# A change to a kernel

A Trainium2 kernel in Tile for eight cores. Each change is traced through the code before it is run; then its result is given, and at the end why.

## The inputs

From the reference program:

~~~python
kernel_name = 'mk_xattn_ffn_d1_seqx_r4_84ec20'
~~~

The reference program's inputs, by name, type and shape, before any split over the cores:

~~~text
x: bfloat16 [32, 112, 512]
ctx_2048: bfloat16 [32, 375, 512]
mask_BxSxS2_ff0: bfloat16 [32, 112, 375]
L0_xattn_wq: bfloat16 [512, 512]
L0_xattn_bq: bfloat16 [512]
L0_xattn_wk: bfloat16 [512, 512]
L0_xattn_bk: bfloat16 [512]
L0_xattn_wv: bfloat16 [512, 512]
L0_xattn_bv: bfloat16 [512]
L0_xattn_wo: bfloat16 [512, 512]
L0_xattn_bo: bfloat16 [512]
L0_ffn_gate_up_proj: bfloat16 [8, 704, 512]
L0_ffn_down_proj: bfloat16 [8, 512, 352]
L0_ffn_router_w: bfloat16 [8, 512]
~~~

## The kernel

This version passes the check below.

~~~python
import contextlib
import numpy as np
from concourse import mybir
import concourse.bass as bass
from concourse.masks import make_identity
from concourse.libnrt import logical_to_physical_core_id, get_dma_mask_from_physical, PhysicalAddress
BF = mybir.dt.bfloat16
F16 = mybir.dt.float16
F32 = mybir.dt.float32
I32 = mybir.dt.int32
AF = mybir.ActivationFunctionType
OP = mybir.AluOpType
AX = mybir.AxisListType
ET = mybir.EngineType
NB, N, C, L, H, D = 4, 112, 512, 375, 16, 32
E, HID = 8, 352
LP = 384
LC = [128, 128, 119]
MAGIC = 1536.0
ISD = float(np.float32(1.0 / np.sqrt(D)))
SHIFT = 36.0
SUM_LO, SUM_HI = 1e-26, 1e35
MASK_HI, MASK_LO, MASK_OFF = 4.0, -80.0, -1000.0
FORCE_SLOW = False
def input_shard_spec():
    A = ("core_a", "core_b", "hbm")
    return {"x": (A, None, None), "ctx_2048": (A, None, None), "mask_BxSxS2_ff0": (A, None, None)}
def kernel(tc, ins, outs):
    nc = tc.nc
    out = outs[0]
    x, ctx, mask = ins["x"], ins["ctx_2048"], ins["mask_BxSxS2_ff0"]
    W = {k: ins["L0_xattn_" + k] for k in ("wq", "wk", "wv", "wo", "bq", "bk", "bv", "bo")}
    gup, dp, rw = ins["L0_ffn_gate_up_proj"], ins["L0_ffn_down_proj"], ins["L0_ffn_router_w"]
    outr = out.rearrange("(r b) n c -> r b n c", b=NB)
    pieces = [(0, 2), (2, 3), (3, 4)]
    gath = [nc.dram_tensor(f"gath{b0}", [8, b1 - b0, N, C], BF) for b0, b1 in pieces]
    with contextlib.ExitStack() as st:
        cst = st.enter_context(tc.sbuf_pool(name="cst", bufs=1))
        psM = st.enter_context(tc.psum_pool(name="psM", bufs=2))
        psT = st.enter_context(tc.psum_pool(name="psT", bufs=2))
        sb = st.enter_context(tc.sbuf_pool(name="att", bufs=1))
        gT = cst.tile([128, E, 4, 2 * HID], BF, name="gT")
        dT = cst.tile([128, E, 3, C], BF, name="dT")
        x1 = cst.tile([N, NB, C], F32, name="x1")
        hT = cst.tile([128, 4, NB * N], BF, name="hT")
        cwT = cst.tile([E, NB * N], BF, name="cwT")
        identb = cst.tile([128, 128], BF, name="identb")
        identh = cst.tile([128, 128], F16, name="identh")
        identf = cst.tile([128, 128], F32, name="identf")
        onesf = cst.tile([128, 128], F32, name="onesf")
        sp = contextlib.ExitStack()
        pr = sp.enter_context(tc.sbuf_pool(name="prep", bufs=1))
        xn = sb.tile([N, NB, C], BF, name="xn")
        ofa = sb.tile([128, NB * C], F32, name="ofa")
        wo_n = ofa[:, :2 * C].bitcast(BF).rearrange("p (j c) -> p j c", j=4)
        wo_q = ofa[:, 2 * C:].bitcast(F16).rearrange("p (j c) -> p j c", j=4)
        wn = {"wq": pr.tile([128, 4, C], BF, name="n_wq"), "wo": wo_n}
        wT = {k: sb.tile([128, 4, C], BF, name="T_" + k) for k in ("wk", "wv", "wo")}
        wT["wq"] = pr.tile([128, 4, C], BF, name="T_wq")
        cTs = sb.tile([128, NB, 4, LP], BF, name="cT")
        cT = [cTs[:, b] for b in range(NB)]
        cO = [0, 0, 0, LP - L]
        ctxf = ctx.rearrange("b l c -> (b l) c")
        mk = sb.tile([N, NB, LP], BF, name="mk")
        pb = pr.tile([128, 2, 4], BF, name="pb")
        bvb = sb.tile([128, C], BF, name="bvb")
        bob = sb.tile([128, C], BF, name="bob")
        rwn = sb.tile([E, C], BF, name="rwn")
        nc.gpsimd.memset(mk[:, :, L:], 0.0)
        make_identity(nc, identb[:])
        nc.sync.dma_start(out=xn[:], in_=x.rearrange("b n c -> n b c"))
        nc.scalar.dma_start(out=wn["wq"][:], in_=W["wq"].rearrange("(j p) c -> p j c", p=128))
        def load_ctx(b):
            nc.sync.dma_start_transpose(out=cT[b], in_=ctxf[b * L - cO[b]:b * L - cO[b] + LP])
        nc.sync.dma_start_transpose(out=wT["wk"][:], in_=W["wk"][:, :])
        load_ctx(0)
        nc.sync.dma_start_transpose(out=wT["wv"][:], in_=W["wv"][:, :])
        load_ctx(1)
        nc.sync.dma_start(out=wn["wo"], in_=W["wo"].rearrange("(j p) c -> p j c", p=128))
        nc.sync.dma_start(out=mk[:, :, :L], in_=mask.rearrange("b n l -> n b l"))
        load_ctx(2)
        load_ctx(3)
        for e in range(E):
            nc.sync.dma_start_transpose(out=gT[:, e], in_=gup[e])
            nc.sync.dma_start_transpose(out=dT[:, e, 0:2], in_=dp[e, :, 0:256])
            nc.sync.dma_start_transpose(out=dT[:, e, 2:3], in_=dp[e, :, 224:352])
        nc.gpsimd.dma_start(out=pb[:, 0], in_=W["bq"].rearrange("(j p) -> p j", p=128))
        nc.gpsimd.dma_start(out=pb[:, 1], in_=W["bk"].rearrange("(j p) -> p j", p=128))
        nc.gpsimd.dma_start(out=rwn[:], in_=rw[:, :])
        nc.gpsimd.dma_start(out=bob[:], in_=W["bo"][:].partition_broadcast(128))
        nc.gpsimd.dma_start(out=bvb[:], in_=W["bv"][:].partition_broadcast(128))
        nc.vector.tensor_copy(out=identh[:], in_=identb[:])
        nc.vector.tensor_copy(out=identf[:], in_=identb[:])
        nc.gpsimd.memset(onesf[:], 1.0)
        consts = cst.tile([128, 4], F32, name="consts")
        nc.gpsimd.memset(consts[:, 0:1], -SHIFT)
        nc.gpsimd.memset(consts[:, 1:2], -MAGIC)
        nc.gpsimd.memset(consts[:, 2:3], float(np.e))
        nc.gpsimd.memset(consts[:, 3:4], MAGIC)
        mhalf = cst.tile([128, 4], F32, name="mhalf")
        nc.gpsimd.memset(mhalf[:], -0.5)
        okone = cst.tile([128, 1], BF, name="okone")
        nc.gpsimd.memset(okone[:], 1.0)
        iot = cst.tile([128, E], F32, name="iot")
        for e in range(E):
            nc.gpsimd.memset(iot[:, e:e + 1], float(e))
        kT = sb.tile([128, NB, 4, LP], BF, name="kT")
        V = sb.tile([128, 3, NB * H, D + 1], BF, name="V")
        qT = sb.tile([128, NB, 4, N], BF, name="qT")
        for b in range(NB):
            nc.gpsimd.memset(kT[:, b, :, L:], 0.0)
        for k in range(3):
            nc.gpsimd.memset(V[:, k, :, D:], 1.0)
        rsum = sb.tile([N, NB, H], F32, name="rsum")
        def quant_scales(pool, am, rows, ncol, tag):
            s = pool.tile([128, ncol], F32, name="s_" + tag)
            inv = pool.tile([128, ncol], F32, name="i_" + tag)
            nc.vector.tensor_scalar(out=s[:rows], in0=am, scalar1=1.0 / 127.0, scalar2=1e-8, op0=OP.mult, op1=OP.max)
            nc.vector.reciprocal(out=inv[:rows], in_=s[:rows])
            return s, inv
        T = dict(PE=0.0, ACT=0.0, DVE=0.0, POOL=0.0)
        R = {}
        taken = dict(mm=0, tr=0, S=0, gu=0)
        depth = dict(mm=2, tr=2, S=2, gu=3)
        streams = []
        HOP = 0.2
        def slot(kind):
            return f"{kind}.{taken[kind] % depth[kind]}"
        def take(kind):
            t = slot(kind)
            taken[kind] += 1
            R.pop(t, None)
            return t
        def use(eng, us, *made):
            T[eng] += us
            for t in made:
                R[t] = T[eng] + HOP
        def reset():
            top = max(T.values())
            for e in T:
                T[e] = top
            for kind in depth:
                for i in range(depth[kind]):
                    R[f"{kind}.{i}"] = 0.0
        def begins(want):
            eng, deps = want
            t = T[eng]
            for d in deps:
                d = d() if callable(d) else slot(d) if d in depth else d
                if d not in R:
                    return None
                t = max(t, R[d])
            return t
        def step(stream):
            eng, t = stream[1][0], begins(stream[1])
            T[eng] = t
            stream[1] = next(stream[2], None)
            if stream[1] is None:
                streams.remove(stream)
        def start(pri, task):
            want = next(task, None)
            if want is not None:
                streams.append([pri, want, task])
                streams.sort(key=lambda x: x[0])
        def run_all():
            while streams:
                able = [(begins(x[1]), x) for x in streams]
                able = [x for x in able if x[0] is not None]
                first = min(x[0] for x in able)
                step(next(x for t, x in able if t <= first + 0.25))
        def tick():
            again = True
            while again:
                again = False
                for x in list(streams):
                    t = begins(x[1])
                    if t is not None and t <= T["PE"] + 0.15:
                        step(x)
                        again = True
        def mm_tile():
            return psM.tile([128, C], F32, name="mm")
        def fold_max(src, rows, op1, op2, dst, tag):
            f1 = pr.tile([128, 4, 256], BF, name="f1")
            f2 = pr.tile([128, 4, 128], BF, name="f2")
            nc.vector.tensor_tensor(out=f1[:rows], in0=src[:rows, :, :256], in1=src[:rows, :, 256:], op=op1)
            nc.vector.tensor_tensor(out=f2[:rows], in0=f1[:rows, :, :128], in1=f1[:rows, :, 128:], op=op2)
            nc.vector.tensor_reduce(out=dst, in_=f2[:rows], axis=AX.X, op=op2)
        sw, inv_w, qh_w = {}, {}, {}
        def w_absmax(k):
            f = pr.tile([128, 4, C], BF, name="wf")
            nc.scalar.activation(out=f[:], in_=wn[k][:], func=AF.Abs)
            return f
        def w_scales(k, f):
            am = sb.tile([128, 4], F32, name="am_" + k)
            fold_max(f, 128, OP.max, OP.max, am[:], k)
            sw[k], inv_w[k] = quant_scales(sb, am[:], 128, 4, k)
        def w_quant(k, js, on_act=True):
            if k not in qh_w:
                qh_w[k] = pr.tile([128, 4, C], F16, name="qh")
            for j in js:
                if on_act:
                    nc.scalar.activation(out=qh_w[k][:, j], in_=wn[k][:, j], func=AF.Identity, bias=consts[:, 3:4], scale=inv_w[k][:, j:j + 1])
                else:
                    nc.vector.tensor_scalar(out=qh_w[k][:, j], in0=wn[k][:, j], scalar1=inv_w[k][:, j:j + 1], scalar2=MAGIC, op0=OP.mult, op1=OP.add)
        def w_transpose(k, ch):
            t = psT.tile([128, 2, C], F16, name="tr")
            for cj in range(2):
                for oj in range(4):
                    nc.tensor.transpose(t[:, cj, oj * 128:(oj + 1) * 128], qh_w[k][:, oj, (2 * ch + cj) * 128:(2 * ch + cj + 1) * 128], identh[:])
            nc.scalar.activation(out=wT[k][:, 2 * ch:2 * ch + 2], in_=t[:], func=AF.Identity, bias=consts[:, 1:2])
        def projK(b, o):
            p, t = mm_tile(), f"k{b}.{o}"
            free = take("mm")
            for k in range(4):
                nc.tensor.matmul(p[:, :L], lhsT=wT["wk"][:, k, o * 128:(o + 1) * 128], rhs=cT[b][:, k, cO[b]:cO[b] + L], start=(k == 0), stop=(k == 3))
            use("PE", 0.77, t)
            eng = "DVE" if b and T["DVE"] + 0.3 < T["ACT"] else "ACT"
            yield eng, [t]
            if eng == "DVE":
                nc.vector.tensor_scalar(out=kT[:, b, o, :L], in0=p[:, :L], scalar1=biasf[:, 1, o:o + 1], scalar2=None, op0=OP.add)
            else:
                nc.scalar.activation(out=kT[:, b, o, :L], in_=p[:, :L], func=AF.Identity, bias=biasf[:, 1, o:o + 1])
            use(eng, 0.5, free, f"K{b}.{o}")
        def projV(b, k):
            p, t = mm_tile(), f"v{b}.{k}"
            free = take("mm")
            for kk in range(4):
                nc.tensor.matmul(p[:LC[k]], lhsT=cT[b][:, kk, cO[b] + k * 128:cO[b] + k * 128 + LC[k]], rhs=wT["wv"][:, kk], start=(kk == 0), stop=(kk == 3))
            pv3 = p[:LC[k]].rearrange("p (h d) -> p h d", d=D)
            use("PE", 1.05, t)
            yield "DVE", [t]
            nc.vector.tensor_tensor(out=V[:LC[k], k, b * H:(b + 1) * H, :D], in0=pv3, in1=bvb[:LC[k]].rearrange("p (h d) -> p h d", d=D), op=OP.add)
            use("DVE", 0.6, free, f"V{b}.{k}")
        ms = contextlib.ExitStack()
        ms.enter_context(tc.manual_schedule(engines={ET.PE, ET.Activation, ET.DVE, ET.Pool, ET.SP}))
        biasf = sb.tile([128, 2, 4], F32, name="biasf")
        nc.gpsimd.tensor_scalar(out=biasf[:, 1], in0=pb[:, 1], scalar1=1.0, scalar2=None, op0=OP.mult)
        nc.gpsimd.tensor_scalar(out=biasf[:, 0], in0=pb[:, 0], scalar1=ISD, scalar2=None, op0=OP.mult)
        wf = w_absmax("wq")
        st6 = pr.tile([N, NB, 6], F32, name="st6")
        mv = sb.tile([N, NB, 2], F32, name="mv")
        for b in range(NB):
            nc.vector.bn_stats(out=st6[:, b], in_=xn[:, b])
        for b in range(NB):
            nc.vector.bn_aggr(out=mv[:, b], in_=st6[:, b])
        rstd = pr.tile([N, NB], F32, name="rstd")
        nc.vector.tensor_scalar(out=rstd[:], in0=mv[:, :, 1], scalar1=1e-5, scalar2=None, op0=OP.add)
        nc.gpsimd.tensor_tensor(out=rstd[:], in0=rstd[:], in1=mhalf[:N], op=OP.pow)
        w_scales("wq", wf)
        mx = pr.tile([N, 2, NB], F32, name="mx")
        fold_max(xn, N, OP.max, OP.max, mx[:, 0], "a")
        fold_max(xn, N, OP.min, OP.min, mx[:, 1], "b")
        a2 = pr.tile([N, 2, NB], F32, name="a2")
        nc.vector.tensor_tensor(out=a2[:, 0], in0=mx[:, 0], in1=mv[:, :, 0], op=OP.subtract)
        nc.vector.tensor_tensor(out=a2[:, 1], in0=mv[:, :, 0], in1=mx[:, 1], op=OP.subtract)
        aa = pr.tile([N, NB], F32, name="aa")
        nc.vector.tensor_tensor(out=aa[:], in0=a2[:, 0], in1=a2[:, 1], op=OP.max)
        nc.vector.tensor_tensor(out=aa[:], in0=aa[:], in1=rstd[:], op=OP.mult)
        sx, ivx = quant_scales(sb, aa[:], N, NB, "x")
        nc.vector.tensor_tensor(out=ivx[:N], in0=ivx[:N], in1=rstd[:], op=OP.mult)
        qb = pr.tile([N, NB], F32, name="qb")
        nc.vector.tensor_tensor(out=qb[:], in0=ivx[:N], in1=mv[:, :, 0], op=OP.mult)
        nc.vector.tensor_scalar(out=qb[:], in0=qb[:], scalar1=-1.0, scalar2=MAGIC, op0=OP.mult, op1=OP.add)
        qx = pr.tile([N, NB, C], F16, name="qx")
        for b in range(NB):
            nc.vector.tensor_scalar(out=qx[:, b], in0=xn[:, b], scalar1=ivx[:N, b:b + 1], scalar2=qb[:, b:b + 1], op0=OP.mult, op1=OP.add)
        dg = pr.tile([N, NB, N], F32, name="dg")
        for b in range(NB):
            nc.gpsimd.tensor_scalar(out=dg[:, b], in0=identf[:N, :N], scalar1=sx[:N, b:b + 1], scalar2=ISD, op0=OP.mult, op1=OP.mult)
        w_quant("wq", (0, 1))
        list(projK(0, 0))
        list(projK(0, 1))
        w_quant("wq", (2, 3))
        list(projK(0, 2))
        list(projK(0, 3))
        w_transpose("wq", 0)
        w_transpose("wq", 1)
        xT = pr.tile([128, 4, NB * N], BF, name="xT")
        for half in range(2):
            t = psT.tile([128, 2, C], F16, name="tr")
            for jj in range(2):
                for b in range(NB):
                    nc.tensor.transpose(t[:, jj, b * N:(b + 1) * N], qx[:, b, (2 * half + jj) * 128:(2 * half + jj + 1) * 128], identh[:N, :N])
            if half == 0:
                nc.vector.tensor_scalar(out=xT[:, 0:2], in0=t[:, :, :NB * N], scalar1=-MAGIC, scalar2=None, op0=OP.add)
            else:
                nc.scalar.activation(out=xT[:, 2:4], in_=t[:, :, :NB * N], func=AF.Identity, bias=consts[:, 1:2])
        sxp = mm_tile()
        nc.tensor.matmul(sxp[:, :NB * N], lhsT=onesf[:N], rhs=dg[:].rearrange("p b n -> p (b n)"), start=True, stop=True)
        sxb = pr.tile([128, NB * N], F32, name="sxb")
        nc.vector.tensor_copy(out=sxb[:], in_=sxp[:, :NB * N])
        for o in range(4):
            p = mm_tile()
            for k in range(4):
                nc.tensor.matmul(p[:, :NB * N], lhsT=wT["wq"][:, k, o * 128:(o + 1) * 128], rhs=xT[:, k], start=(k == 0), stop=(k == 3))
            qf = pr.tile([128, NB * N], F32, name="qf", bufs=2)
            nc.vector.scalar_tensor_tensor(out=qf[:], in0=p[:, :NB * N], scalar=sw["wq"][:, o:o + 1], in1=sxb[:], op0=OP.mult, op1=OP.mult)
            nc.scalar.activation(out=qT[:, :, o], in_=qf[:].rearrange("p (b n) -> p b n", n=N), func=AF.Identity, bias=biasf[:, 0, o:o + 1])
        rwT = sb.tile([128, 4, E], BF, name="rwT")
        rwp = psT.tile([128, 2, C], BF, name="tr")
        for j in range(4):
            nc.tensor.transpose(rwp[:, 0, j * E:(j + 1) * E], rwn[:, j * 128:(j + 1) * 128], identb[:E, :E])
        nc.vector.tensor_copy(out=rwT[:], in_=rwp[:, 0, :4 * E].rearrange("p (j e) -> p j e", e=E))
        sp.close()
        wk3 = st.enter_context(tc.sbuf_pool(name="wk3", bufs=2, reuse_waits="tile"))
        swo = sb.tile([128, C], F32, name="swo")
        def prep_wo():
            am = sb.tile([128, 4], F32, name="am_wo")
            yield "DVE", ["wo"]
            for j in range(4):
                nc.vector.tensor_reduce(out=am[:, j:j + 1], in_=wn["wo"][:, j], axis=AX.X, op=OP.max, apply_absolute_value=True)
                use("DVE", 0.6)
                yield "DVE", []
            s, inv = quant_scales(sb, am[:], 128, 4, "wo")
            use("DVE", 0.5)
            for j in range(4):
                nc.vector.tensor_scalar(out=wo_q[:, j], in0=wn["wo"][:, j], scalar1=inv[:, j:j + 1], scalar2=MAGIC, op0=OP.mult, op1=OP.add)
            use("DVE", 0.9, "wo_q")
            dgo = wk3.tile([128, C], F32, name="yf", bufs=1)
            yield "POOL", ["wo_q"]
            for j in range(4):
                nc.gpsimd.tensor_scalar(out=dgo[:, j * 128:(j + 1) * 128], in0=identf[:], scalar1=s[:, j:j + 1], scalar2=None, op0=OP.mult)
            use("POOL", 2.3, "dgo")
            for ch in range(2):
                yield "PE", ["wo_q", "tr"]
                free = take("tr")
                t = psT.tile([128, 2, C], F16, name="tr")
                for cj in range(2):
                    for oj in range(4):
                        nc.tensor.transpose(t[:, cj, oj * 128:(oj + 1) * 128], wo_q[:, oj, (2 * ch + cj) * 128:(2 * ch + cj + 1) * 128], identh[:])
                use("PE", 0.5, "wo_t")
                yield "ACT", ["wo_t"]
                nc.scalar.activation(out=wT["wo"][:, 2 * ch:2 * ch + 2], in_=t[:], func=AF.Identity, bias=consts[:, 1:2])
                use("ACT", 0.95, free)
            yield "PE", ["mm", "dgo"]
            free = take("mm")
            swp = mm_tile()
            nc.tensor.matmul(swp[:], lhsT=onesf[:], rhs=dgo[:], start=True, stop=True)
            use("PE", 1.05, "swp")
            yield "ACT", ["swp"]
            nc.scalar.copy(out=swo[:], in_=swp[:])
            use("ACT", 0.53, free, "wo_done")
            for b in range(NB):
                yield "POOL", []
                nc.gpsimd.tensor_tensor(out=x1[:, b], in0=xn[:, b], in1=bob[:N], op=OP.add)
                use("POOL", 1.1, f"xb{b}")
        def small(n, cols, dt=F32):
            return wk3.tile([N, cols], dt, name=n)
        def post(b, slow=False):
            q = "s" if slow else b
            yield "DVE", [f"of{q}.0", f"of{q}.1"]
            of = ofa[:N, bass.ds(b * C, C)]
            x1b = x1[:, bass.ds(b, 1), :].rearrange("p o c -> p (o c)")
            am = small("am", 1)
            nc.vector.tensor_reduce(out=am[:], in_=of, axis=AX.X, op=OP.max, apply_absolute_value=True)
            use("DVE", 0.6)
            yield "DVE", []
            so, ivo = quant_scales(wk3, am[:], N, 1, "o")
            qo = wk3.tile([N, C], F16, name="qo")
            nc.vector.tensor_scalar(out=qo[:], in0=of, scalar1=ivo[:N], scalar2=MAGIC, op0=OP.mult, op1=OP.add)
            use("DVE", 0.85, f"qo{q}")
            yield "PE", [f"qo{q}", "tr"]
            free = take("tr")
            t = psT.tile([128, 2, C], F16, name="tr")
            for j in range(4):
                nc.tensor.transpose(t[:, 0, j * N:(j + 1) * N], qo[:, j * 128:(j + 1) * 128], identh[:N, :N])
            use("PE", 0.25, f"ot{q}")
            eng = "DVE" if slow or T["DVE"] <= T["ACT"] else "ACT"
            yield eng, [f"ot{q}"]
            oT = wk3.tile([128, 4, N], BF, name="oT")
            if eng == "DVE":
                nc.vector.tensor_scalar(out=oT[:], in0=t[:, 0, :4 * N].rearrange("p (j n) -> p j n", n=N), scalar1=-MAGIC, scalar2=None, op0=OP.add)
            else:
                nc.scalar.activation(out=oT[:], in_=t[:, 0, :4 * N].rearrange("p (j n) -> p j n", n=N), func=AF.Identity, bias=consts[:, 1:2])
            use(eng, 0.4, free, f"oT{q}")
            yield "PE", [f"oT{q}", "mm", "wo_done"]
            free = take("mm")
            y = mm_tile()
            for j in range(4):
                nc.tensor.matmul(y[:N], lhsT=oT[:, j], rhs=wT["wo"][:, j], start=(j == 0), stop=(j == 3))
            use("PE", 1.05, f"y{q}")
            yield "DVE", [f"y{q}", f"xb{q}"]
            yf = wk3.tile([128, C], F32, name="yf", bufs=1)
            nc.vector.scalar_tensor_tensor(out=yf[:N], in0=y[:N], scalar=so[:N], in1=swo[:N], op0=OP.mult, op1=OP.mult)
            use("DVE", 0.66, free)
            if slow:
                nc.vector.tensor_tensor(out=x1b, in0=xn[:, bass.ds(b, 1), :].rearrange("p o c -> p (o c)"), in1=bob[:N], op=OP.add)
            nc.vector.tensor_tensor(out=x1b, in0=yf[:N], in1=x1b, op=OP.add)
            use("DVE", 0.7)
            yield "DVE", []
            s6, m2, r2 = small("s6", 6), small("m2", 2), small("r2", 1)
            nc.vector.bn_stats(out=s6[:], in_=x1b)
            nc.vector.bn_aggr(out=m2[:], in_=s6[:])
            nc.vector.tensor_scalar(out=r2[:], in0=m2[:, 1:2], scalar1=1e-5, scalar2=None, op0=OP.add)
            nc.gpsimd.tensor_tensor(out=r2[:], in0=r2[:], in1=mhalf[:N, :1], op=OP.pow)
            use("DVE", 1.1)
            T["POOL"] = max(T["POOL"], T["DVE"] + HOP)
            use("POOL", 0.5, f"r{q}")
            yield "DVE", [f"r{q}"]
            hb = wk3.tile([N, C], BF, name="hb")
            nc.vector.tensor_scalar(out=hb[:], in0=x1b, scalar1=m2[:, 0:1], scalar2=r2[:], op0=OP.subtract, op1=OP.mult)
            use("DVE", 0.46, f"hb{q}")
            yield "PE", [f"hb{q}", "tr"]
            free = take("tr")
            t = psT.tile([128, 2, C], BF, name="tr")
            for j in range(4):
                nc.tensor.transpose(t[:, 0, j * N:(j + 1) * N], hb[:, j * 128:(j + 1) * 128], identb[:N, :N])
            use("PE", 0.25, f"ht{q}")
            yield "ACT", [f"ht{q}"]
            nc.scalar.copy(out=hT[:, :, bass.ds(b * N, N)], in_=t[:, 0, :4 * N].rearrange("p (j n) -> p j n", n=N))
            use("ACT", 0.42, free, f"hT{q}")
            yield "PE", [f"hT{q}", "mm"]
            free = take("mm")
            lg = mm_tile()
            for j in range(4):
                nc.tensor.matmul(lg[:N, :E], lhsT=hT[:, j, bass.ds(b * N, N)], rhs=rwT[:, j], start=(j == 0), stop=(j == 3))
            use("PE", 0.1, f"lg{q}")
            yield "DVE", [f"lg{q}"]
            lgs, m8, i8 = small("lgs", E), small("m8", 8), small("i8", 8, mybir.dt.uint32)
            nc.vector.tensor_copy(out=lgs[:], in_=lg[:N, :E])
            nc.vector.max(out=m8[:], in_=lgs[:])
            nc.vector.max_index(out=i8[:], in_max=m8[:], in_values=lgs[:])
            i2, df, ex, w1 = small("i2", 2), small("df", 1), small("ex", 1), small("w1", 2)
            nc.vector.tensor_tensor(out=df[:], in0=m8[:, 1:2], in1=m8[:, 0:1], op=OP.subtract)
            nc.gpsimd.tensor_tensor(out=ex[:], in0=consts[:N, 2:3], in1=df[:], op=OP.pow)
            use("DVE", 0.9, free)
            T["POOL"] = max(T["POOL"], T["DVE"] + HOP)
            use("POOL", 0.5, f"ex{q}")
            yield "DVE", [f"ex{q}"]
            nc.vector.tensor_copy(out=i2[:], in_=i8[:, 0:2])
            nc.vector.tensor_scalar(out=w1[:, 0:1], in0=ex[:], scalar1=1.0, scalar2=None, op0=OP.add)
            nc.vector.reciprocal(out=w1[:, 0:1], in_=w1[:, 0:1])
            nc.vector.tensor_tensor(out=w1[:, 1:2], in0=w1[:, 0:1], in1=ex[:], op=OP.mult)
            c1, c2, cw = small("c1", E), small("c2", E), small("cw", E, BF)
            nc.vector.tensor_scalar(out=c1[:], in0=iot[:N], scalar1=i2[:, 0:1], scalar2=w1[:, 0:1], op0=OP.is_equal, op1=OP.mult)
            nc.vector.tensor_scalar(out=c2[:], in0=iot[:N], scalar1=i2[:, 1:2], scalar2=w1[:, 1:2], op0=OP.is_equal, op1=OP.mult)
            nc.vector.tensor_tensor(out=cw[:], in0=c1[:], in1=c2[:], op=OP.add)
            use("DVE", 1.4, f"cw{q}")
            yield "PE", [f"cw{q}", "tr"]
            free = take("tr")
            t = psT.tile([128, 2, C], BF, name="tr")
            nc.tensor.transpose(t[:E, 0, :N], cw[:], identb[:N, :N])
            use("PE", 0.06, f"ct{q}")
            yield "ACT", [f"ct{q}"]
            nc.scalar.copy(out=cwT[:, bass.ds(b * N, N)], in_=t[:E, 0, :N])
            use("ACT", 0.15, free, f"cwT{q}")
        def normalise(O, nh, sums, dst):
            rc = wk3.tile([N, 8], F32, name="rc")
            nc.vector.tensor_copy(out=sums, in_=O[:N, :, D])
            nc.vector.reciprocal(out=rc[:, :nh], in_=sums)
            nc.vector.tensor_tensor(out=dst.rearrange("p (h d) -> p h d", d=D), in0=O[:N, :, :D], in1=rc[:, :nh].unsqueeze(2).to_broadcast([N, nh, D]), op=OP.mult)
        def slow_attn(b, sl):
            with tc.For_i(0, 4) as g:
                qs = sl.tile([128, N], BF, name="qs")
                nc.vector.tensor_copy(out=qs[:], in_=qT[:, bass.ds(b, 1), bass.ds(g, 1), :])
                ks = sl.tile([128, LP], BF, name="ks")
                nc.vector.tensor_copy(out=ks[:], in_=kT[:, bass.ds(b, 1), bass.ds(g, 1), :])
                for j in range(4):
                    S = mm_tile()
                    nc.tensor.matmul(S[:N, :L], lhsT=qs[32 * j:32 * j + 32, :], rhs=ks[32 * j:32 * j + 32, :L], start=True, stop=True, tile_position=(32 * j, 0))
                    sm = sl.tile([N, L], F32, name="sm")
                    nc.vector.tensor_tensor(out=sm[:], in0=S[:N, :L], in1=mk[:, bass.ds(b, 1), :L], op=OP.add)
                    nm = small("nm", 1)
                    nc.vector.tensor_reduce(out=nm[:], in_=sm[:], axis=AX.X, op=OP.max)
                    nc.vector.tensor_scalar(out=nm[:], in0=nm[:], scalar1=-1.0, scalar2=None, op0=OP.mult)
                    pn = sl.tile([N, L], BF, name="pn")
                    nc.scalar.activation(out=pn[:], in_=sm[:], func=AF.Exp, bias=nm[:])
                    t = psT.tile([128, 2, C], BF, name="tr")
                    for k in range(3):
                        nc.tensor.transpose(t[:LC[k], 0, k * N:(k + 1) * N], pn[:, k * 128:k * 128 + LC[k]], identb[:N, :N])
                    pT = sl.tile([128, 3, N], BF, name="pT")
                    for k in range(3):
                        nc.vector.tensor_copy(out=pT[:LC[k], k], in_=t[:LC[k], 0, k * N:(k + 1) * N])
                    O = mm_tile()
                    for k in range(3):
                        nc.tensor.matmul(O[:N, :D + 1], lhsT=pT[:LC[k], k], rhs=V[:LC[k], k, bass.ds(b * H + g * 4 + j, 1), :], start=(k == 0), stop=(k == 2))
                    rs = small("rs", 1)
                    normalise(O[:, :D + 1].rearrange("p (h d) -> p h d", d=D + 1), 1, rs[:], ofa[:N, bass.ds(b * C + (g * 4 + j) * D, D)])
        fb = st.enter_context(tc.sbuf_pool(name="ffn", bufs=2, reuse_waits="tile"))
        HO = [0, 128, 224]
        CH = 3 * E
        NP = CH // 2
        at = [fb.tile([128, CH, 128], BF, name="at0", bufs=1)[:], cTs[:, 2:4].rearrange("p b j l -> p (b j l)").rearrange("p (c n) -> p c n", n=128)]
        okv = at[0].rearrange("p c n -> p (c n)")
        okm = okv[:N, :NB * LP].rearrange("p (b l) -> p b l", b=NB)
        okt = okv[:N, NB * LP:(NB + 2) * LP].rearrange("p (b l) -> p b l", b=2)
        outt = wT["wk"][:N]
        cbs, Ys, hs = {}, {}, {}
        def weights(b, e):
            yield "PE", [f"cwT{b}", "mm"]
            free = take("mm")
            cp = mm_tile()
            for i in range(4):
                nc.tensor.matmul(cp[:, i * N:(i + 1) * N], lhsT=identb[:E, e + i:e + i + 1].to_broadcast([E, 128]), rhs=cwT[:, b * N:b * N + N], start=True, stop=True)
            use("PE", 0.23, f"cp{b}.{e}")
            yield "ACT", [f"cp{b}.{e}"]
            cb = fb.tile([128, 4 * N], BF, name="cb", bufs=4)
            nc.scalar.copy(out=cb[:], in_=cp[:, :4 * N])
            use("ACT", 0.43, free, f"cb{b}.{e}")
            for i in range(4):
                yield "DVE", [f"cb{b}.{e}"] + ([f"used{b - 1}.{e + i - 2}"] if b and e + i > 1 else [])
                h = fb.tile([128, 4, N], BF, name="hs", bufs=10)
                nc.vector.tensor_tensor(out=h[:], in0=hT[:, :, b * N:b * N + N], in1=cb[:, i * N:(i + 1) * N].unsqueeze(1).to_broadcast([128, 4, N]), op=OP.mult)
                hs[b, e + i] = h
                use("DVE", 0.3, f"hs{b}.{e + i}")
        last_exp = []
        late_psum = []
        def gu_kind():
            return slot("gu" if late_psum else "mm")
        def gate_up(b, i):
            es = sorted({2 * i // 3, (2 * i + 1) // 3})
            yield "PE", [gu_kind, f"hT{b}"] + [f"hs{b}.{e}" for e in es]
            if late_psum:
                free = take("gu")
                gu = late_psum[0].tile([128, 4 * 128], F32, name="gu", bufs=3)
            else:
                free = take("mm")
                gu = mm_tile()
            gu = gu[:].rearrange("p (s n) -> p s n", s=4)
            for s in range(4):
                e, j = divmod(2 * i + s % 2, 3)
                o = s // 2 * HID + HO[j]
                for k in range(4):
                    rhs = hs[b, e][:, k] if s > 1 else hT[:, k, b * N:b * N + N]
                    nc.tensor.matmul(gu[:, s, :N], lhsT=gT[:, e, k, o:o + 128], rhs=rhs, start=(k == 0), stop=(k == 3))
                use("PE", 0.23, f"gu{b}.{i}.{s}")
                if s == 1:
                    yield "PE", []
            for c in (2 * i, 2 * i + 1):
                if c % 3 == 2:
                    R[f"used{b}.{c // 3}"] = T["PE"]
            start(0, act(b, i, gu, free))
        def act(b, i, gu, free):
            yield "ACT", [f"gu{b}.{i}.1"]
            sg = fb.tile([128, 2, N], BF, name="sg", bufs=4)
            a = at[b % 2][:, 2 * i:2 * i + 2, :N]
            th = None
            if last_exp:
                nc.scalar.activation(out=sg[:], in_=gu[:, 0:2, :N], func=AF.Silu)
            else:
                th = fb.tile([128, 2, N], F32, name="th", bufs=1)
                nc.scalar.activation(out=th[:], in_=gu[:, 0:2, :N], func=AF.Tanh, scale=0.5)
            use("ACT", 0.27, f"sg{b}.{i}")
            if th is not None:
                T["DVE"] = max(T["DVE"], T["ACT"] + HOP)
                nc.vector.scalar_tensor_tensor(out=sg[:], in0=th[:], scalar=1.0, in1=gu[:, 0:2, :N], op0=OP.add, op1=OP.mult)
                use("DVE", 0.35)
            yield "DVE", [f"sg{b}.{i}", f"gu{b}.{i}.3"]
            if th is not None:
                nc.vector.scalar_tensor_tensor(out=a, in0=sg[:], scalar=0.5, in1=gu[:, 2:4, :N], op0=OP.mult, op1=OP.mult)
            else:
                nc.vector.tensor_tensor(out=a, in0=gu[:, 2:4, :N], in1=sg[:], op=OP.mult)
            use("DVE", 0.3, free, f"at{b}.{i}")
        def slow_gate_up(e, sl):
            sel = small("sel", E, BF)
            nc.vector.tensor_scalar(out=sel[:E, 0:1], in0=identb[:E, bass.ds(e, 1)], scalar1=1.0, scalar2=None, op0=OP.mult)
            cp = mm_tile()
            nc.tensor.matmul(cp[:, :N], lhsT=sel[:E, 0:1].to_broadcast([E, 128]), rhs=cwT[:, :N], start=True, stop=True)
            cb = sl.tile([128, N], BF, name="scb")
            nc.scalar.copy(out=cb[:], in_=cp[:, :N])
            hse = sl.tile([128, 4, N], BF, name="shs")
            nc.vector.tensor_tensor(out=hse[:], in0=hT[:, :, :N], in1=cb[:].unsqueeze(1).to_broadcast([128, 4, N]), op=OP.mult)
            for j in range(3):
                gu = mm_tile()
                for s in range(2):
                    for k in range(4):
                        nc.tensor.matmul(gu[:, s * 256:s * 256 + N], lhsT=gT[:, bass.ds(e, 1), k, s * HID + HO[j]:s * HID + HO[j] + 128], rhs=hse[:, k] if s else hT[:, k, :N], start=(k == 0), stop=(k == 3))
                sg = sl.tile([128, N], BF, name="ssg")
                nc.scalar.activation(out=sg[:], in_=gu[:, :N], func=AF.Silu)
                nc.vector.tensor_tensor(out=at[0][:, bass.ds(e * 3 + j, 1), :N], in0=gu[:, 256:256 + N], in1=sg[:], op=OP.mult)
        def down(b, c):
            e, i = divmod(c, 3)
            if c == 0:
                Ys[b] = late_psum[0].tile([128, C], F32, name="Y", bufs=1)
            nc.tensor.matmul(Ys[b][:], lhsT=at[b % 2][:, c], rhs=dT[:, e, i], start=(c == 0), stop=(c == CH - 1))
            use("PE", 0.26)
            if c == CH - 1:
                nc.vector.tensor_tensor(out=outt[:, b], in0=Ys[b][:N], in1=x1[:, b], op=OP.add)
        def gather(p):
            b0, b1 = pieces[p]
            mine = outt[:, b0:b1]
            nc.scalar.dma_start(out=out[b0:b1].rearrange("b n c -> n b c"), in_=mine)
            with tc.collective(replica_groups=[list(range(8))], shared_outs=[gath[p][:]], sems=1, stream=f"piece{p}") as cc:
                (recv,) = cc.sems
                for arm in tc.SwitchCoreId([ET.Pool, ET.SP], n=256):
                    rank = arm.logical % 8
                    base = arm.logical - rank
                    par = arm.node_id_4 & 1
                    phys = [logical_to_physical_core_id(base % 128 + r, par, trn_type="TRN2") for r in range(8)]
                    masks = [get_dma_mask_from_physical(phys[r], phys[0]) for r in range(8)]
                    if rank:
                        pa = PhysicalAddress.from_phys(phys[0])
                        cc.remote_dma(gath[p][rank].rearrange("b n c -> n b c"), mine, remote_sem=recv, pid=pa.pnc, routing_id=pa.rid, dma_engine_mask=masks[rank])
                    else:
                        cc.wait_entry_barrier(synchronizes=[gath[p][:]])
                        cc.wait_inc(recv, sum(bin(m).count("1") for m in masks[1:]), acquire=[gath[p][:]])
                        nc.sync.dma_start(out=outr[1:8, b0:b1], in_=gath[p][1:8])
        def mask_ok():
            for half in range(2):
                h2 = slice(2 * half, 2 * half + 2)
                yield "DVE", ["mk"]
                nc.vector.tensor_scalar(out=okm[:, h2], in0=mk[:, h2], scalar1=MASK_LO, scalar2=None, op0=OP.is_ge)
                use("DVE", 0.27)
                yield "DVE", []
                nc.vector.tensor_scalar(out=okt, in0=mk[:, h2], scalar1=MASK_OFF, scalar2=None, op0=OP.is_le)
                use("DVE", 0.27)
                yield "DVE", []
                nc.vector.tensor_tensor(out=okm[:, h2], in0=okm[:, h2], in1=okt, op=OP.add)
                use("DVE", 0.47)
                yield "DVE", []
                nc.vector.tensor_scalar(out=okt, in0=mk[:, h2], scalar1=MASK_HI, scalar2=None, op0=OP.is_le)
                use("DVE", 0.27)
                yield "DVE", []
                nc.vector.tensor_tensor(out=okm[:, h2], in0=okm[:, h2], in1=okt, op=OP.mult)
                use("DVE", 0.47, "okm")
            yield "PE", ["okm", "mm"]
            free = take("mm")
            p = mm_tile()
            for b in range(NB):
                nc.tensor.matmul(p[:1, :LP], lhsT=okone[:N], rhs=okm[:, b], start=(b == 0), stop=(b == NB - 1))
            use("PE", 0.8, "okp")
            yield "DVE", ["okp"]
            nc.vector.tensor_reduce(out=tmk[:], in_=p[:1, :LP], axis=AX.X, op=OP.add)
            use("DVE", 0.46, free)
            yield "POOL", ["okp"]
            nc.gpsimd.memset(at[0][:, :, N:], 0.0)
            use("POOL", 0.4, "at0")
        flags = sb.tile([1, 1], I32, name="flags")
        tmk = sb.tile([1, 1], F32, name="tmk")
        def check():
            yield "DVE", [f"of{b}.{h}" for b in range(NB) for h in range(2)]
            ok = wk3.tile([N, 2, NB, H], F32, name="ok", bufs=1)
            nc.vector.tensor_scalar(out=ok[:, 0], in0=rsum[:], scalar1=SUM_LO, scalar2=None, op0=OP.is_ge)
            nc.vector.tensor_scalar(out=ok[:, 1], in0=rsum[:], scalar1=SUM_HI, scalar2=None, op0=OP.is_le)
            use("DVE", 0.3, "ok")
            yield "PE", ["ok", "mm"]
            free = take("mm")
            p = mm_tile()
            nc.tensor.matmul(p[:1, :2 * NB * H], lhsT=onesf[:N, :1], rhs=ok[:].rearrange("p a b h -> p (a b h)"), start=True, stop=True)
            use("PE", 0.3, "okq")
            yield "DVE", ["okq"]
            tot = wk3.tile([1, 1], F32, name="tot", bufs=1)
            nc.vector.tensor_reduce(out=tot[:], in_=p[:1, :2 * NB * H], axis=AX.X, op=OP.add)
            good = float(N * NB * (LP + 2 * H))
            nc.vector.tensor_scalar(out=flags[:], in0=tot[:], scalar1=tmk[:], scalar2=good + (1.0 if FORCE_SLOW else 0.0), op0=OP.add, op1=OP.is_lt)
            use("DVE", 0.6, free)
        spP = contextlib.ExitStack()
        pp = spP.enter_context(tc.sbuf_pool(name="pp", bufs=1, reuse_waits="tile"))
        spS = contextlib.ExitStack()
        psS = spS.enter_context(tc.psum_pool(name="psS", bufs=2))
        Pt = [pp.tile([128, 3, H * N + 16], BF, name=f"P{i}") for i in range(2)]
        for i in range(2):
            nc.gpsimd.memset(Pt[i][:, :, H * N:], 0.0)
        ets, Ss = {}, {}
        def exp_mask(b, mt, free):
            yield "ACT", [f"mt{b}"]
            ets[b] = pp.tile([128, 3, N], BF, name="et", bufs=2)
            nc.scalar.activation(out=ets[b][:], in_=mt[:, 0, :3 * N].rearrange("p (k n) -> p k n", n=N), func=AF.Exp)
            use("ACT", 0.34, free, f"et{b}")
        def scores():
            for b in range(NB):
                yield "PE", ["tr", "mk"] + ([f"mul{b - 2}.{k}" for k in range(3)] if b > 1 else [])
                free = take("tr")
                mt = psT.tile([128, 2, C], BF, name="tr")
                for k in range(3):
                    nc.tensor.transpose(mt[:, 0, k * N:(k + 1) * N], mk[:, b, k * 128:(k + 1) * 128], identb[:N, :N])
                use("PE", 0.17, f"mt{b}")
                start(0, exp_mask(b, mt, free))
                for k in range(3):
                    for jh in range(2):
                        yield "PE", ["S"] + [f"K{b}.{o}" for o in range(4)]
                        free = take("S")
                        S = psS.tile([128, 2, C], F32, name="S")
                        for g in range(4):
                            for j in (2 * jh, 2 * jh + 1):
                                nc.tensor.matmul(S[:, j % 2, g * N:(g + 1) * N], lhsT=kT[32 * j:32 * j + 32, b, g, k * 128:(k + 1) * 128],
                                                 rhs=qT[32 * j:32 * j + 32, b, g], start=True, stop=True, tile_position=(32 * j, 0))
                        Ss[b, k, jh] = S, free
                        use("PE", 0.3, f"S{b}.{k}.{jh}")
        def exps():
            for b in range(NB):
                for k in range(3):
                    for jh in range(2):
                        yield "ACT", [f"S{b}.{k}.{jh}"] + ([f"pv{b - 2}.0", f"pv{b - 2}.1"] if b > 1 else [])
                        S, free = Ss[b, k, jh]
                        Pv = Pt[b % 2][:, k, :H * N].rearrange("p (g j n) -> p j g n", j=4, n=N)
                        nc.scalar.activation(out=Pv[:, 2 * jh:2 * jh + 2], in_=S[:, :, :4 * N].rearrange("p j (g n) -> p j g n", n=N), func=AF.Exp, bias=consts[:, 0:1])
                        use("ACT", 0.89, free, f"P{b}.{k}.{jh}")
            last_exp.append(True)
            spS.close()
            late_psum.append(st.enter_context(tc.psum_pool(name="psF", bufs=2)))
        def mask_mult(ks, eng, step, us):
            for b in range(NB):
                for k in ks:
                    for h in range(0, H, step):
                        yield eng, [f"P{b}.{k}.0", f"P{b}.{k}.1", f"et{b}"]
                        pk = Pt[b % 2][:LC[k], k, h * N:(h + step) * N].rearrange("p (h n) -> p h n", n=N)
                        (nc.gpsimd if eng == "POOL" else nc.vector).tensor_tensor(out=pk, in0=pk, in1=ets[b][:LC[k], k:k + 1, :].to_broadcast([LC[k], step, N]), op=OP.mult)
                        use(eng, us, *([f"mul{b}.{k}"] if h + step == H else []))
        def norm(b, hh, O, free):
            yield "DVE", [f"pv{b}.{hh}"]
            normalise(O[:, :8 * (D + 1)].rearrange("p (h d) -> p h d", d=D + 1), 8, rsum[:, b, hh * 8:hh * 8 + 8], ofa[:N, b * C + hh * 256:b * C + (hh + 1) * 256])
            use("DVE", 0.75, free, f"of{b}.{hh}")
        def pv():
            for b in range(NB):
                P = Pt[b % 2]
                for hh in range(2):
                    yield "PE", ["mm"] + [f"mul{b}.{k}" for k in range(3)] + [f"V{b}.{k}" for k in range(3)] + ["wo_done"]
                    free = take("mm")
                    O = mm_tile()
                    for h8 in range(8):
                        h = hh * 8 + h8
                        for k in range(3):
                            nc.tensor.matmul(O[:, h8 * (D + 1):(h8 + 1) * (D + 1)], lhsT=P[:LC[k], k, h * N:h * N + 128], rhs=V[:LC[k], k, b * H + h], start=(k == 0), stop=(k == 2))
                    use("PE", 0.66, f"pv{b}.{hh}")
                    start(0, norm(b, hh, O, free))
        def project():
            for v in range(NB):
                for f, b, i in [(projV, v, i) for i in range(3)] + [(projK, v + 1, i) for i in range(4) if v + 1 < NB]:
                    yield "PE", ["mm", f"c{b}", "wv"]
                    start(0, f(b, i))
        def pairs():
            for i in range(NP):
                yield from gate_up(0, i)
        def clear_dT():
            for e in range(E):
                yield "POOL", ["dT"]
                nc.gpsimd.memset(dT[0:32, e, 2], 0.0)
                use("POOL", 0.46)
        def then(*tasks):
            for t in tasks:
                yield from t
        reset()
        base = T["PE"]
        for t, at_us in dict(wo=3.0, mk=0.0, wv=1.5, c0=0.0, c1=1.0, c2=6.0, c3=8.0, dT=40.0).items():
            R[t] = base + at_us
        start(1, exps())
        start(2, scores())
        start(3, mask_mult((0,), "POOL", 4, 1.0))
        start(3, mask_mult((1, 2), "DVE", H, 1.0))
        start(3, pv())
        start(4, then(post(0), weights(0, 0), weights(0, 4)))
        start(5, post(1))
        start(6, prep_wo())
        start(7, mask_ok())
        start(8, project())
        start(9, check())
        start(9, clear_dT())
        start(10, pairs())
        run_all()
        behind = nc.gpsimd.memset(cst.tile([1, 1], F32, name="mark")[:], 0.0)
        ms.close()
        for p in range(len(pieces)):
            tc.hold_ready_signals([list(range(8))], behind.ins, stream=f"piece{p}")
        ms.enter_context(tc.manual_schedule(engines={ET.PE, ET.Activation, ET.DVE, ET.Pool, ET.SP}))
        spP.close()
        flag = nc.values_load(flags[:], engines=[ET.PE, ET.Activation, ET.DVE, ET.Pool, ET.SP], min_val=0, max_val=1)
        with tc.If(flag > 0):
            with tc.sbuf_pool(name="slow", bufs=2) as sl:
                with tc.For_i(0, NB) as bi:
                    slow_attn(bi, sl)
                with tc.For_i(0, 2) as bi:
                    for _ in post(bi, slow=True):
                        pass
                with tc.For_i(0, E) as ei:
                    slow_gate_up(ei, sl)
        nc.gpsimd.memset(at[1][:, :, N:], 0.0)
        reset()
        start(0, then(weights(1, 0), weights(1, 4)))
        todo = [(0, 0, c) for c in range(CH)]
        for t in range(NB * NP - NP + 2):
            b, i = divmod(t + NP, NP)
            if i == 0 and b + 1 < NB:
                start(5, then(post(b + 1), weights(b + 1, 0), weights(b + 1, 4)))
            if t == 0:
                for _ in range(8):
                    down(*todo.pop(0)[1:])
                    tick()
            if b < NB:
                for want in gate_up(b, i):
                    while begins(want) is None:
                        step(next(x for x in streams if begins(x[1]) is not None))
                    T["PE"] = begins(want)
                    tick()
                todo += [(t, b, 2 * i), (t, b, 2 * i + 1)]
            for _ in range(4 if len(todo) > 6 else 2):
                if not todo or (todo[0][1] and t - todo[0][0] < 1):
                    break
                tick()
                _, bd, cd = todo.pop(0)
                down(bd, cd)
                if cd == CH - 1:
                    if bd == 0:
                        ms.close()
                        ms.enter_context(tc.manual_schedule(engines={ET.PE, ET.Activation, ET.DVE}))
                    for p in range(len(pieces)):
                        if pieces[p][1] == bd + 1:
                            gather(p)
                    break
            tick()
        assert not todo and not streams
        ms.close()
~~~

## The check

Each version is built for the chip and then run in the instruction-level simulator with its race detector on. The run must end, and the outputs must be finite and agree with the reference within bounds. A version can fail by a data race, a semaphore race, a deadlock, NaN or inf, wrong values, a read of memory that it has not written, or a refusal by the build. The simulator fills memory that was never written with NaN and refuses most reads of bytes that still belong to an earlier tile. Tile gives a tile its slot at its first write; tiles of one tag take their slots in the order in which the code first writes them, while other ready work may be reordered; a deadlock over slots is found when the kernel is built.

## Change 1, to the kernel above

~~~diff
--- before.py
+++ after.py
@@ -228,9 +228,14 @@
                 nc.tensor.matmul(p[:LC[k]], lhsT=cT[b][:, kk, cO[b] + k * 128:cO[b] + k * 128 + LC[k]], rhs=wT["wv"][:, kk], start=(kk == 0), stop=(kk == 3))
             pv3 = p[:LC[k]].rearrange("p (h d) -> p h d", d=D)
             use("PE", 1.05, t)
-            yield "DVE", [t]
-            nc.vector.tensor_tensor(out=V[:LC[k], k, b * H:(b + 1) * H, :D], in0=pv3, in1=bvb[:LC[k]].rearrange("p (h d) -> p h d", d=D), op=OP.add)
-            use("DVE", 0.6, free, f"V{b}.{k}")
+            eng = "DVE" if T["DVE"] < T["ACT"] else "ACT"
+            yield eng, [t]
+            Vo = V[:LC[k], k, b * H:(b + 1) * H, :D]
+            if eng == "DVE":
+                nc.vector.tensor_copy(out=Vo, in_=pv3)
+            else:
+                nc.scalar.copy(out=Vo, in_=pv3)
+            use(eng, 0.57, free, f"V{b}.{k}")
         ms = contextlib.ExitStack()
         ms.enter_context(tc.manual_schedule(engines={ET.PE, ET.Activation, ET.DVE, ET.Pool, ET.SP}))
         biasf = sb.tile([128, 2, 4], F32, name="biasf")
@@ -476,6 +481,8 @@
                         nc.tensor.matmul(O[:N, :D + 1], lhsT=pT[:LC[k], k], rhs=V[:LC[k], k, bass.ds(b * H + g * 4 + j, 1), :], start=(k == 0), stop=(k == 2))
                     rs = small("rs", 1)
                     normalise(O[:, :D + 1].rearrange("p (h d) -> p h d", d=D + 1), 1, rs[:], ofa[:N, bass.ds(b * C + (g * 4 + j) * D, D)])
+                    o = ofa[:N, bass.ds(b * C + (g * 4 + j) * D, D)]
+                    nc.vector.tensor_tensor(out=o, in0=o, in1=bvb[:N, bass.ds((g * 4 + j) * D, D)], op=OP.add)
         fb = st.enter_context(tc.sbuf_pool(name="ffn", bufs=2, reuse_waits="tile"))
         HO = [0, 128, 224]
         CH = 3 * E
@@ -621,7 +628,7 @@
             use("PE", 0.8, "okp")
             yield "DVE", ["okp"]
             nc.vector.tensor_reduce(out=tmk[:], in_=p[:1, :LP], axis=AX.X, op=OP.add)
-            use("DVE", 0.46, free)
+            use("DVE", 0.46, free, "tmk")
             yield "POOL", ["okp"]
             nc.gpsimd.memset(at[0][:, :, N:], 0.0)
             use("POOL", 0.4, "at0")
@@ -638,7 +645,7 @@
             p = mm_tile()
             nc.tensor.matmul(p[:1, :2 * NB * H], lhsT=onesf[:N, :1], rhs=ok[:].rearrange("p a b h -> p (a b h)"), start=True, stop=True)
             use("PE", 0.3, "okq")
-            yield "DVE", ["okq"]
+            yield "DVE", ["okq", "tmk"]
             tot = wk3.tile([1, 1], F32, name="tot", bufs=1)
             nc.vector.tensor_reduce(out=tot[:], in_=p[:1, :2 * NB * H], axis=AX.X, op=OP.add)
             good = float(N * NB * (LP + 2 * H))
@@ -700,12 +707,16 @@
         def norm(b, hh, O, free):
             yield "DVE", [f"pv{b}.{hh}"]
             normalise(O[:, :8 * (D + 1)].rearrange("p (h d) -> p h d", d=D + 1), 8, rsum[:, b, hh * 8:hh * 8 + 8], ofa[:N, b * C + hh * 256:b * C + (hh + 1) * 256])
-            use("DVE", 0.75, free, f"of{b}.{hh}")
+            use("DVE", 0.75, free, f"on{b}.{hh}")
+            yield "POOL", [f"on{b}.{hh}"]
+            o = ofa[:N, b * C + hh * 256:b * C + (hh + 1) * 256]
+            nc.gpsimd.tensor_tensor(out=o, in0=o, in1=bvb[:N, hh * 256:(hh + 1) * 256], op=OP.add)
+            use("POOL", 0.57, f"of{b}.{hh}")
         def pv():
             for b in range(NB):
                 P = Pt[b % 2]
                 for hh in range(2):
-                    yield "PE", ["mm"] + [f"mul{b}.{k}" for k in range(3)] + [f"V{b}.{k}" for k in range(3)] + ["wo_done"]
+                    yield "PE", ["mm"] + [f"mul{b}.{k}" for k in range(3)] + [f"V{b}.{k}" for k in range(3)] + ["wo_q" if b < 2 else "wo_done"]
                     free = take("mm")
                     O = mm_tile()
                     for h8 in range(8):
@@ -732,19 +743,19 @@
                 yield from t
         reset()
         base = T["PE"]
-        for t, at_us in dict(wo=3.0, mk=0.0, wv=1.5, c0=0.0, c1=1.0, c2=6.0, c3=8.0, dT=40.0).items():
+        for t, at_us in dict(wo=0.0, mk=0.0, wv=1.5, c0=0.0, c1=1.0, c2=6.0, c3=8.0, dT=40.0).items():
             R[t] = base + at_us
-        start(1, exps())
+        start(10, exps())
         start(2, scores())
         start(3, mask_mult((0,), "POOL", 4, 1.0))
-        start(3, mask_mult((1, 2), "DVE", H, 1.0))
-        start(3, pv())
-        start(4, then(post(0), weights(0, 0), weights(0, 4)))
-        start(5, post(1))
-        start(6, prep_wo())
-        start(7, mask_ok())
-        start(8, project())
-        start(9, check())
+        start(1, mask_mult((1, 2), "DVE", H, 1.0))
+        start(1, pv())
+        start(3, then(post(0), weights(0, 0), weights(0, 4)))
+        start(6, post(1))
+        start(3, prep_wo())
+        start(9, mask_ok())
+        start(4, project())
+        start(7, check())
         start(9, clear_dT())
         start(10, pairs())
         run_all()
~~~

### Trace

**Step 1. The diff, hunk by hunk.**
- `projV`: adds no bias; the PSUM result goes to `V` by `nc.vector.tensor_copy` or `nc.scalar.copy`. Touches one `mm` bank and `V`.
- `slow_attn`: adds `bvb[:N, bass.ds((g * 4 + j) * D, D)]` to 32 columns of `ofa` on DVE.
- `mask_ok`: publishes the key `tmk`.
- `check`: its last stage also waits for `tmk`.
- `norm`: publishes `on{b}.{hh}`, then a GpSimd add of `bvb` into 256 columns of `ofa` publishes `of{b}.{hh}`.
- `pv`: for b < 2 waits for `wo_q` instead of `wo_done`.
- Start table: `wo=0.0`; priorities of most streams move.

**Step 2. The algebra of the moved bias.** Previously V held v + bv, so the result was sum(p·(v + bv)) / sum(p). Column `D` of `V` is the memset 1.0, which `projV` does not touch, so `normalise` still divides by sum(p). The result is sum(p·v)/sum(p), and bv is added once afterwards. These are equal apart from rounding. Column check: head h occupies columns h·32 to h·32+31. For hh = 1 the slice is 256:512 both in `ofa` relative to b·C and in `bvb`. The slow path uses (g·4+j)·32 in both tensors, and its `V` index is `b * H + g * 4 + j`. No head is missed or doubled.

**Step 3. Operand legality.** `pv3` is [LC, 16, 32] fp32 in PSUM and `Vo` is the same shape, bf16 in SBUF. For k = 2 both have 119 partitions. The Trainium skill (PSUM page) lets ScalarE and VectorE read PSUM. The GpSimd add has `ofa` and `bvb`, both SBUF, starting at partition 0, each [112, 256]; no PSUM operand occurs. `out` equals `in0` exactly, elementwise. Fp32 with bf16 inputs is a mix for which the skill's GPSIMD page states no ban, saying the ordinary elementwise path computes in fp32. `bvb` is written by its DMA long before and lives in `sb`, which is not closed.

**Step 4. Can `ofa` be overwritten while `wo` data is needed?** `wo_n` is `ofa[:, :2 * C]`, columns 0–1023; `wo_q` is columns 1024–2047. `norm` for b = 0 writes 0–511, and for b = 1 writes 512–1023: only `wo_n`. Its readers are the four reduces and the four quantising `tensor_scalar` instructions, all issued before `use("DVE", 0.9, "wo_q")`. So `wo_q` suffices for b < 2. For b = 2 the range is 1024–1535, which overlaps `wo_q`; its readers are the sixteen transposes, issued before `wo_done`, which remains the wait. Program order is right in both cases, and Tile derives semaphores from the accesses to tile `ofa`.

**Step 5. Consumers that once inherited `wo_done` through `pv`.** `post(0)` may now begin before it. Its use of `wT["wo"]` is behind `[f"oT{q}", "mm", "wo_done"]`, and `swo` is read later still. `x1[:, b]` is behind `xb{q}`. The tag `yf` has one slot: `dgo` writes it first, `swp` reads it before `wo_done`, and `yf` of `post` comes afterwards. The slot order holds.

**Step 6. Could the emission loop find nothing able to run?** `prep_wo` needs `tr` and `mm`. A holder of `mm` among `projV`, `projK`, `norm`, `mask_ok` and `check` returns it after its own matmul. `check` now has a stage waiting for `tmk` while holding an `mm` slot: is that circular? `check` takes `mm` at its second stage, and `mask_ok` also needs `mm` before `tmk`. There are two slots, and the other is always released by streams that do not wait for `check`; `mask_ok` needs only one. No cycle. `exps` at b = 2 waits for `pv0.*`, which wait for `mul0`, `V0` and `wo_q`; none waits for later exps. For b ≥ 2 `wo_done` depends on `prep_wo` alone.

**Step 7. Engine queue cycles.** The new Pool add follows DVE `normalise`, which follows the PE `pv` matmuls, which follow the Pool `mul` already issued. Each edge points backwards. `post(b)` reads `of` only after both `of{q}.0` and `of{q}.1`, so the absolute maximum includes the bias. The engine choice in `projV` is made before the `yield`, and the same engine is charged and releases the slot.

**Step 8. `at[0]` shared by `mask_ok` and `pairs`.** `okm` and `okt` overlay `at[0]`, and `act(0, i)` writes `at[0][:, 2i:2i+2, :N]`. No key orders them; only emission order does, and `mask_ok` dropped from 7 to 9. Could `okm` be written after activations? `gate_up(0, 0)` needs `hT0` and `hs0.0`. Approximate clocks from base: `prep_wo` holds DVE until 3.8. `mul0.0` on Pool is four 1.0 steps plus competition with `dgo` at 2.3, ending near 9. `pv`, `norm` and the Pool adds bring `of0.1` to about 12–13. The chain of `post(0)` then sums to about 13 with its hops, and `weights(0, 0)` adds more: `hs0.0` is near 27 or later. `mask_ok` needs only about 4 of DVE, in eleven pieces, and runs whenever no better stream is within 0.25. DVE is heavily loaded by multiplies, copies and norms, but the waits on PE, ACT and Pool in `post(0)` leave gaps. Completion before 27 is likely, though established only by estimate. `mask_ok` also keeps better priority than `pairs` at 10.

**Step 9. `tmk`, and exps at priority 10.** `flags` reads `tmk` with `scalar1=tmk[:]`. The new key places its writer, the `tensor_reduce`, earlier in the program, so it closes an ordering hole. If `pairs` starts before the last exp, `act` takes the Tanh form, (tanh(x/2)+1)·x·0.5, which equals Silu. `psF` opens only after `spS.close()`: 2+2+4 banks become 2+2+3+1, eight both times. `et` and `Pt` reuse still waits through `mul{b-2}` and `pv{b-2}`.

**Step 10. Weighing.** No certain fault appears. The riskiest new access is `norm` writing `ofa` over the `wo` staging for b < 2; `["wo_q" if b < 2 else "wo_done"]` with the column split closes it. The residual doubt is the unkeyed order of `mask_ok` against `pairs`, which would show as wrong values. The forecast is a pass.

Verdict before the run: it passes the check (chance of passing: 79 in 100).

### Result

The version passed the check.

## Why change 1 passed

A near version read memory that it had not written, or went out of bounds:

~~~text
concourse.bass_interp.WorkerFailure: Worker process crashed during simulation: 1 (exit code 1), 2 (exit code 1), 3 (exit code 1), 4 (exit code 1), 5 (exit code 1), 6 (exit code 1), 7 (exit code 1), 8 (exit code 1)
Worker 1 raised RuntimeError: Attempt to read data for sbuf tensor tmk_395 (id: 69) accessed memory that's uninitialized
(The other workers' errors are in this exception's `raised`, and on stderr.)
~~~

From that version to this one:

~~~diff
--- before.py
+++ after.py
@@ -629,5 +629,5 @@
             yield "DVE", ["okp"]
             nc.vector.tensor_reduce(out=tmk[:], in_=p[:1, :LP], axis=AX.X, op=OP.add)
-            use("DVE", 0.46, free)
+            use("DVE", 0.46, free, "tmk")
             yield "POOL", ["okp"]
             nc.gpsimd.memset(at[0][:, :, N:], 0.0)
@@ -646,5 +646,5 @@
             nc.tensor.matmul(p[:1, :2 * NB * H], lhsT=onesf[:N, :1], rhs=ok[:].rearrange("p a b h -> p (a b h)"), start=True, stop=True)
             use("PE", 0.3, "okq")
-            yield "DVE", ["okq"]
+            yield "DVE", ["okq", "tmk"]
             tot = wk3.tile([1, 1], F32, name="tot", bufs=1)
             nc.vector.tensor_reduce(out=tot[:], in_=p[:1, :2 * NB * H], axis=AX.X, op=OP.add)
~~~

The easiest place to break is `tmk`, the only input of the `flags` test that another stream writes. `mask_ok` writes it with `tensor_reduce(out=tmk[:] ...)`; `check` reads it with `scalar1=tmk[:]`. Program order is made by `run_all`, which takes, among the streams whose keys exist, the one of best priority that can begin within 0.25 of the earliest. The passing kernel had no key here; its order, `start(7, mask_ok())` before `start(9, check())`, likely protected it. Change 1 reverses these to 9 and 7.

The near version differs only in lacking the key: its last `check` stage asked for `["okq"]` alone. The message says data read for `tmk_395` was uninitialized. The printed code has one reader of `tmk`, so the `flags` instruction was emitted before the reduce. Tile draws an ordering from accesses already traced; a read placed before its only write has nothing to wait for.

In this version `begins` returns None while `tmk` is absent from `R`, and only `use("DVE", 0.46, free, "tmk")`, after the reduce, puts it there. The other moved wait, `"wo_q" if b < 2`, also holds: b = 0 and 1 write columns 0 to 1023, whose readers all precede `wo_q`, while `wo_q` itself occupies 1024 to 2047.

On a chip. No chip run of this version is shown, and a pass in the simulator leaves that open.

The trace in hindsight. The forecast was right. Step 9 decided it, saying the new key "closes an ordering hole", though briefly; step 10 ranked `ofa` above it, and the near run shows `tmk` was the place that breaks.

Step 6's reason for "No cycle" is false. `slot` hands out `mm` in strict rotation, so if `check` holds one slot while it waits for `tmk` and another stream takes the other before `mask_ok` does, the next `mm` is the one `check` holds, and `tmk` could never be published. The pass shows only that the emitted order did not meet this.

Step 7 is incomplete: "follows the Pool `mul` already issued". Only k = 0 is on Pool; k = 1 and 2 are on DVE. The edges still point backwards.

Step 10's "which would show as wrong values" is too absolute: a spoiled `okm` count below the threshold would set `flags` and take the slow path, which recomputes.

Step 8 rested on estimated clocks; the near run shows that the reduce of `mask_ok` was still not emitted after all eight `of` keys existed. The pass shows no wrong values from that order in the simulator, but not which path ran. The bias algebra and the `ofa` overlay also held.

To carry over. When a change swaps the priorities of two emitted streams, list each tile one writes and the other reads, and check that the reader's wait names a key published after that write.
